# A change to a kernel

A Trainium2 kernel in raw Bass for eight cores. Each change is traced through the code before it is run; then its result is given, and at the end why.

## The inputs

From the reference program:

~~~python
kernel_name = 'mk_recurrent_d1_jaxref_2048_2eecd5'
~~~

The reference program's inputs, by name, type and shape, before any split over the cores:

~~~text
L0_attn_x: float32 [8, 2048, 2048]
L0_attn_cache_k: float32 [2, 4096, 4, 1, 128]
L0_attn_cache_v: float32 [2, 4096, 4, 1, 128]
L0_attn_wqkv: float32 [3072, 2048]
L0_attn_wo: float32 [2048, 2048]
L0_attn_norm_w: float32 [2048]
L0_ffn_w_gate: float32 [8192, 2048]
L0_ffn_w_up: float32 [8192, 2048]
L0_ffn_w_down: float32 [2048, 8192]
L0_ffn_ln_weight: float32 [8192]
~~~

## The kernel

This version passes the check below. Parts that the changes do not touch are left out, as marked.

~~~python
from contextlib import ExitStack
import numpy as np
import ml_dtypes
import concourse.bass as bass
import concourse.mybir as mybir
from concourse.bass_utils import run_bass_kernel_spmd
F32 = mybir.dt.float32
BF16 = mybir.dt.bfloat16
I16 = mybir.dt.int16
F16 = mybir.dt.float16
F8 = mybir.dt.float8e4
ALU = mybir.AluOpType
# ... lines 13 to 15 left out
S = 2048
D = 2048
# ... lines 18 to 21 left out
NKV = 4
NT = S // 128
NF = D // 128
# ... lines 25 to 35 left out
HPI2 = float(np.float32(np.pi / 2 - np.float64(np.float32(np.pi / 2))))
SINMAX = 3.141592502593994
# ... lines 38 to 44 stand in the diff
           ("A", 3), ("V", 3), ("B", 3), ("C", 3), ("X", 3)]
    start = {4 + 3 * k: 4 + k for k in range(6)} | {24 + 5 * k: 10 + k for k in range(6)}
    k = 0
    for i in range(3, len(UNITS) + 3):
        if i < len(UNITS):
            seq.append(("mm", i))
        for back, what in ((3, "C"), (3, "X"), (2, "B"), (1, "V"), (0, "A")):
# ... lines 52 to 63 left out
def att_schedule(k):
    seq = [("sc", 0)]
    slots = {0: [("onA", 0)], 1: [("onB", 0), ("onA", 1)], 2: [("ot", 0), ("onB", 1), ("onA", 2)],
             3: [("ot", 1), ("onB", 2), ("onA", 3)], 4: [("ot", 2), ("onB", 3)], 5: [("ot", 3)]}
    many = (1, 1, 1, 2, 1, 1, 2, 1, 1, 2, 1, 2)
    for hh in range(4 * NH):
        qb, h = divmod(hh, NH)
        if hh + 1 < 4 * NH:
            seq.append(("sc", hh + 1))
        if qb > 0:
# ... lines 74 to 80 stand in the diff
                    k += 1
        seq.append(("pv", hh))
    seq += [("piece", i) for i in range(k, 128)]
# ... lines 84 to 90 stand in the diff
ATT = att_schedule(NPQ)
# ... lines 92 to 106 stand in the diff
def unit_evictions(i):
    return sum(UNITS[n][1] < 5 for n in range(i + 1)), sum(UNITS[n][1] == 5 for n in range(i + 1))
# ... lines 109 to 115 left out
def quad_pieces(q):
# ... lines 117 to 120 left out
    elif 56 <= q < 120:
# ... lines 122 to 127 left out
PNO = {p: n for n, p in enumerate(PIECES)}
# ... lines 129 to 134 stand in the diff
        self.n = 0
class Chain:
    def __init__(self, eng, own):
        self.eng, self.own, self.last = eng, own, None
    def wait(self):
        if self.last is not None:
            self.eng.wait_ge(self.last.h, self.last.n)
    def done(self, inst, sem=None):
        sem = sem or self.own
        inst.then_inc(sem.h, 1)
        sem.n += 1
# ... lines 146 to 153 stand in the diff
    "dsum dtot dtm dwsc d8 d8_st0 d8_st1 "
    "hvar hrr hsp dw_in0 dw_in1 dw_in2 dw_in3 dw_in4 dw_in5 dw_in6 dw_in7 dw_in8 hr_in hb htm htev dm gsil "
# ... lines 156 to 164 stand in the diff
HS, SG0, D8, CI, SB, LNW, SG1 = 28672, 31744, 92288, 194688, 198784, 204928, 206976
DWO = [f * 2048 for f in range(14)] + [XA[i // 7] + (i % 7) * 2048 for i in range(50)]
HF, HR, HI, HB, XR, SA, GO = 153728, WP, 194688, 186496, 198784, 202880, 204928
ARENA = 208064
EARLY = 204928
def build_program():
    nc = bass.Bass("TRN2", target_bir_lowering=False)
    def dram(name, shape, dt, kind):
        return nc.dram_tensor(name, shape, dt, kind=kind).ap()
# ... lines 174 to 179 left out
    normw_d = dram("normw", [1, D], F32, "ExternalInput")
    lnw_d = dram("lnw", [1, DI], F32, "ExternalInput")
# ... lines 182 to 184 left out
    tpos_np = (ii[:, None] + 128 * np.arange(NT)[None, :]).astype(np.float32)
    ident_d = nc.inline_tensor(np.eye(128, dtype=ml_dtypes.bfloat16), "identc").ap()
    neg_d = nc.inline_tensor(neg_np, "negc").ap()
# ... lines 188 to 195 stand in the diff
    def small(name, cols, dt=F32):
        return nc.alloc_sbuf_tensor(name, [128, cols], dt).ap()
    ident = small("ident", 128, BF16)
    onesq = small("onesq", 128)
    names = "c_ax c_ag c_au o_ssq o_r o_ax o_sp o_t1 o_t2 h_ss h_mx h_r h_ax h_sp h_t1 h_t2 h_ad".split()
    stat = {n: small(n, NT) for n in names}
    o_inv = small("o_inv", 4)
    hss = small("hss", NT * NB)
# ... lines 204 to 207 left out
    def st(name, i):
        return stat[name][:, i:i + 1]
    arena = nc.alloc_sbuf_tensor("arena", [128, ARENA // 2], BF16)
    places = {}
    def at(name, off, cols, dt):
        key = (name, off, cols)
        if key not in places:
            a = arena.ap()[:, off // 2:off // 2 + cols * (4 if dt == F32 else 1 if dt == F8 else 2) // 2]
            places[key] = a if dt == BF16 else a.bitcast(dt)
        return places[key]
# ... lines 218 to 225 left out
    def vdst(t):
        return at("v", VT + t * 1032, 516, BF16).rearrange("p (g n) -> p g n", n=129)[:, :, 0:128]
# ... lines 228 to 231 left out
    def fp(k):
        return at("fp", FP[k % 4], 1024, F32)
    def xt(t):
# ... lines 235 to 244 stand in the diff
        return at("ob", OB + (qb % 2) * 16384 + j * 4096, n, BF16)
    def xa(p, i, f=0, n=128):
        return at("xa", XA[p] + i * 2048 + f * 256, n, BF16 if i < 3 else F16)
    def wb(nb, i, f=0, n=512):
        return at("wb", WB[nb % 2] + i * 4096 + f * 512, n, F8)
    def hs(k):
        return at("hs", HS + (k % 3) * 1024, 512, BF16)
    def sb(i):
        return at("sb", SB + i * 2048, 512, F32)
    def unit(k):
        q, i = divmod(k, 2)
# ... lines 256 to 258 left out
    banks = [nc.alloc_psum_tensor(f"bank{i}", [128, 512], F32) if i >= 4 else None for i in range(8)]
# ... lines 260 to 272 stand in the diff
    def psrc(p):
        if p[0] == "w":
            _, nb, j, r = p
            return (wg_d, wu_d)[r % 2][nb][:, ((r // 2) * 4 + j) * 1024:((r // 2) * 4 + j + 1) * 1024]
        return wd_d[p[1] // 2][:, (p[1] % 2) * 1024:(p[1] % 2 + 1) * 1024]
    def sync_program(e, s):
# ... lines 279 to 281 left out
            e.dma_start(wp(k), wsrc(k)).then_inc(s[f"pc_in{k % 2}"].h, 16)
# ... lines 283 to 289 stand in the diff
                e.wait_ge(s["ci"].h, cis)
                if sums:
# ... lines 292 to 300 stand in the diff
                        dw_d[:, f0:f1, :]).then_inc(s[f"dw_in{g}"].h, 16)
        load_x(0)
        load_x(1)
        e.dma_start(ident, ident_d).then_inc(s["c_ident"].h, 16)
        e.dma_start(freq, bass.AP(freq_d.tensor, 0, [[0, 128], [1, 64]])).then_inc(s["c_freq"].h, 16)
        e.dma_start(tpos, tpos_d).then_inc(s["c_tpos"].h, 16)
# ... lines 307 to 341 stand in the diff
                k = item[1] // 4
                e.wait_ge(s["scm"].h, fills_before(4 * k + 4))
                load_q(k + 3)
            elif item[0] == "piece":
# ... lines 346 to 348 left out
                    load_piece(item[1] + 2)
# ... lines 350 to 355 stand in the diff
                e.wait_ge(s["woe"].h, wo_n + 1)
# ... lines 357 to 363 stand in the diff
                        load_xa(p)
            elif item[0] == "first" and item[1] + 4 < 16:
# ... lines 366 to 368 left out
        e.wait_ge(s["wom"].h, 64)
# ... lines 370 to 396 left out
        for i in range(3):
            e.wait_ge(s[f"h_st{i}"].h, (NB * NT - i + 2) // 3 * 16)
        for i in range(4):
            e.wait_ge(s[f"sa_st{i}"].h, 16 * 16)
        e.wait_ge(s["ci"].h, len(CNO))
        e.wait_ge(s["hsq"].h, NB * NT)
# ... lines 403 to 409 left out
        for i in range(2):
            e.wait_ge(s[f"out_st{i}"].h, NT * 2 * 16)
# ... lines 412 to 415 left out
    def finish(e, s, t):
        for n in range(4):
# ... lines 418 to 428 left out
            if k == NT * 4 - 1:
                for z in (k - 1, k):
                    e.wait_ge(s["osum"].h, z + 1)
                    e.dma_start(out_d[t * 128:(t + 1) * 128, (z % 4) * 512:(z % 4 + 1) * 512],
# ... lines 433 to 439 stand in the diff
                            wqkvT_d[hf * 1024:(hf + 1) * 1024, COLS[m]:COLS[m] + 512].rearrange(
                                "(c p) n -> p c n", p=128)).then_inc(s[f"wq_in{k % 2}"].h, 16)
# ... lines 442 to 463 stand in the diff
                            woT_d[hf * 1024:(hf + 1) * 1024, o * 512:(o + 1) * 512].rearrange(
# ... lines 465 to 467 left out
        def load_lnw(nb):
            if nb >= 2:
                e.wait_ge(s["hln"].h, (nb - 1) * NT)
# ... lines 471 to 477 left out
        for q in range(1, NQD - 7):
# ... lines 479 to 485 left out
            if p % 2 == 0:
# ... lines 487 to 489 left out
                differ("t1", nb, j, 3, 5, 0)
            else:
                e.wait_ge(s["t1"].h, 4 * nb + j + 1)
# ... lines 493 to 496 left out
                    differ("t4", nb, 3, 6, 1, 4)
# ... lines 498 to 545 stand in the diff
            if item[0] == "sc":
# ... lines 547 to 558 stand in the diff
                        dst = (n % 2) * 2 + half
                        if cc < 0:
                            mm = e.matmul(bank(dst), kT(g, c), qT, start=True, stop=True)
                        else:
                            e.matmul(bank(dst, cc * 128, 512 - cc * 128), kT(g, c), qT[:, cc * 128:512],
                                     start=True, stop=True)
                            mm = e.matmul(bank(dst, cc * 128, 128), ident, neg, start=False, stop=True,
                                          skip_group_check=True)
                    mm.then_inc(s["scm"].h, 1)
            elif item[0] == "pv":
                hh = item[1]
                qb, h = divmod(hh, NH)
# ... lines 571 to 576 stand in the diff
                        last = 4 * qb + j
                        for c in range(last + 1):
# ... lines 579 to 602 stand in the diff
                                  at("wo", WO + (k % 2) * 16384 + f * 1024, 512, BF16),
                                  start=(f == 0), stop=(f == NF - 1))
                mm.then_inc(s["wom"].h, 1)
                wo_n += 1
                if wo_n == 48:
                    e.wait_ge(s["wsum"].h, 1)
# ... lines 609 to 615 stand in the diff
                mm = e.matmul(bank(dst), xa(p, a, f), wb(nb, b, f), start=(start and f == 0), stop=(f == 7),
                              skip_group_check=not start)
            mm.then_inc(s["prod"].h, 1)
        for q in range(NQD + 1):
            nb, p = divmod(q, 8)
            x, y, w = q % 2, 2 + q % 2, 4 + q % 2
            if q < NQD:
                if nb == 0:
                    e.wait_ge(s[f"xa_in{p}"].h, 48)
# ... lines 625 to 640 left out
            if q < NQD:
# ... lines 642 to 645 left out
                if p == 0:
                    e.wait_ge(s["t1"].h, 4 * (nb + 1))
# ... lines 648 to 654 left out
            if q == 55:
                e.wait_ge(s["dtot"].h, 1)
                e.matmul(bank(6, 0, 1), onesq, wtot[:, 2:3], start=True, stop=True).then_inc(s["dtm"].h, 1)
        e.wait_ge(s["si1"].h, NQD)
        e.wait_ge(s["si0"].h, NQD)
        e.wait_ge(s["hprod"].h, NB * NT)
        e.wait_ge(s["hsq"].h, NB * NT)
        e.wait_ge(s["dwsc"].h, 1)
        def turn(t, b):
# ... lines 664 to 667 left out
            for i in range(8):
                mm = e.transpose(banks[6 + n % 2].ap().bitcast(BF16)[:, i * 128:(i + 1) * 128],
                                 at("hb", HB + ((b // 2) % 2) * 4096 + ((b % 2) * 8 + i) * 256, 128, BF16), ident)
            mm.then_inc(s["htm"].h, 1)
        for b in range(8):
            turn(0, b)
        for t in range(NT):
            e.wait_ge(s["htev"].h, 8 * (t + 1))
            for half in range(2):
                if t > 0:
                    e.wait_ge(s["gsil"].h, (t - 1) * 4 + half * 2 + 2)
                for f in range(NI):
                    if t == 0 and half == 0 and f in (0, 14, 21, 28, 35, 42, 49, 56, 63):
                        e.wait_ge(s[f"dw_in{max(f // 7 - 1, 0)}"].h, 16)
                    for n in range(2):
                        mm = e.matmul(bank(half * 2 + n), at("hf", HF + (t % 2) * 16384 + f * 256, 128, BF16),
# ... lines 684 to 686 left out
                mm.then_inc(s["dm"].h, 1)
    def vector_program(v, s):
# ... lines 689 to 698 left out
        def tables():
# ... lines 700 to 708 left out
            for half in range(2):
# ... lines 710 to 721 left out
                c.done(v.tensor_scalar(r[half], r[half], SINMAX, -SINMAX, ALU.min, ALU.max), s["red"])
            stab = at("st", ST, 2048, F32).rearrange("p (t n) -> p t n", n=128)
# ... lines 724 to 726 left out
        def scale_tables(t):
            ct, stb = at("ct", CT + t * 256, 64, F32), at("st", ST + t * 512, 128, F32)
# ... lines 729 to 740 stand in the diff
                t = item[1]
                v.wait_ge(s[f"x_in{t % 2}"].h, (t // 2 + 1) * 16)
                c.done(v.reduce_max(st("c_max", t), xt(t), axis=AX.X))
                c.done(v.tensor_reduce(st("c_min", t), xt(t), axis=AX.X, op=ALU.min))
            elif what == "V":
                t = item[1]
                m, t1 = st("c_m", t), st("c_t1", t)
                v.wait_ge(s["xs"].h, t + 1)
# ... lines 749 to 757 left out
            elif what == "B":
                t = item[1]
                m, r, t1, t2 = st("c_m", t), st("c_r", t), st("c_t1", t), st("c_t2", t)
                v.wait_ge(s["rr"].h, t + 1)
# ... lines 762 to 771 left out
                c.done(v.tensor_scalar(st("c_sp", t), t2, 127.0, r, ALU.mult, ALU.mult))
                c.wait()
                c.done(v.tensor_scalar(st("c_bp", t), m, st("c_sp", t), -1.0, ALU.mult, ALU.mult), s["spb"])
                ax = st("c_ax", t)
                c.done(v.tensor_single_scalar(ax, t1, INV127, ALU.mult))
                if t > 0:
                    scale_tables(t)
# ... lines 779 to 791 stand in the diff
                if m == 5:
                    continue
                n = unit_evictions(i)[0]
                t2 = at("rt2", RT, 512, F32)
                t1 = at("rt1", RT + 2048, 512, F32).rearrange("p (h k n) -> p h k n", k=2, n=64)
# ... lines 797 to 829 stand in the diff
            src = at("ci", CI + (n % 2) * 2048, 1024, I16)
            if p[0] == "w":
                _, nb, j, r = p
                if nb >= 2 and j + r == 0:
                    v.wait_ge(s["prod"].h, MADE[("P3", 8 * nb - 9)])
                dst, sem = wb(nb, (0, 5, 1, 2)[r], 2 * j, 1024), s["tern"]
            else:
# ... lines 837 to 839 left out
                dst, sem = at("d8", D8 + (i % 2) * 1024, 1024, F8), s["d8"]
            c.wait()
            c.done(v.tensor_scalar(dst, src, 1.0, -1.0, ALU.min, ALU.max, saturate=False), sem)
# ... lines 843 to 846 left out
        def sums(p):
            a11, a12, a22 = (xa(p, i, 0, 1024) for i in range(3))
            s1, s2, s3, s4 = (xa(p, i, 0, 1024) for i in range(3, 7))
            a21 = at("a21", XA[p] + 6 * 2048, 1024, BF16)
            v.wait_ge(s[f"xa_in{p}"].h, 48)
            c.done(v.tensor_tensor(s1, a21, a22, ALU.add), s["asum"])
            c.done(v.tensor_tensor(s3, a11, a21, ALU.subtract), s["asum"])
            c.wait()
# ... lines 855 to 862 stand in the diff
            if what == "pv":
                hh = item[1]
                qb, h = divmod(hh, NH)
                for jp in range(2):
                    inv = o_inv[:, 2 * jp:2 * jp + 2]
                    b = bank(4 + jp)
                    v.wait_ge(s["pvm"].h, 2 * hh + jp + 1)
                    c.wait()
                    c.done(v.reciprocal(inv, bass.AP(b.tensor, b.offset + 128, [b.ap[0], [129, 2]])))
                    dst = ob(qb, 2 * jp, 4096).rearrange("p (j n) -> p j n", n=2048)[:, :, h * 128:(h + 1) * 128]
# ... lines 873 to 876 left out
            elif what == "piece" and item[1] % 2:
                k = item[1]
                v.wait_ge(s["pc_in1"].h, (k // 2 + 1) * 16)
                c.done(v.reduce_sum(wacc[:, k:k + 1], wp(k), axis=AX.X, apply_absolute_value=True), s["pcv"])
            elif what == "onA":
                _, qb, j = item
# ... lines 883 to 885 left out
                v.wait_ge(s["osq"].h, n + 1)
# ... lines 887 to 891 left out
            elif what == "onB":
                _, qb, j = item
                n = qb * 4 + j
                r, t1, t2 = st("o_r", n), st("o_t1", n), st("o_t2", n)
                v.wait_ge(s["orr"].h, n + 1)
                small_rsqrt(r, t2, t1)
                c.wait()
                c.done(v.tensor_scalar(t1, st("o_sp", n), r, 1e-5, ALU.mult, ALU.max))
                c.wait()
                c.done(v.tensor_single_scalar(st("o_ax", n), t1, INV127, ALU.mult))
                c.done(v.reciprocal(t2, t1))
                c.wait()
# ... lines 904 to 919 stand in the diff
                if r == 1:
                    differ("t1", 0, j, 3, 5, 0)
                elif r == 3:
# ... lines 923 to 925 left out
            elif what == "sums":
                sums(item[1])
            elif what == "wo":
                _, qb, o, j = item
                v.wait_ge(s["wom"].h, wo_n + 1)
# ... lines 931 to 937 stand in the diff
                        sem, count = summed(k)
                        v.wait_ge(s[sem].h, count)
                    c.done(v.reduce_sum(wtot[:, 0:2], wacc.rearrange("p (w n) -> p w n", n=64), axis=AX.X), s["wsum"])
                    v.wait_ge(s["wtm"].h, 1)
                    c.wait()
                    c.done(v.tensor_scalar(wsc[:, 0:2], bank(6, 0, 2), 1.0 / NEL, 1e-5, ALU.mult, ALU.max))
# ... lines 944 to 966 left out
        v.wait_ge(s["wom"].h, 64)
# ... lines 968 to 1012 left out
        r, t1, t2 = stat["h_r"], stat["h_t1"], stat["h_t2"]
# ... lines 1014 to 1062 left out
        for t in range(NT):
# ... lines 1064 to 1070 left out
            if t + 1 < NT:
                for q in range(2, 4):
                    quantize(t + 1, q)
                    turned(t + 1, 2 * q)
# ... lines 1075 to 1081 stand in the diff
            a.wait_ge(s[f"pc_in{k % 2}"].h, (k // 2 + 1) * 16)
            c.done(a.activation(wp(k), wp(k), ACT.Abs, accum_out=wacc[:, k:k + 1]), s["pc"])
        def round_piece(p):
            n, k = PNO[p], CNO[p]
            a.wait_ge(s[f"fp_in{n % 4}"].h, (n // 4 + 1) * 16)
            if k >= 2:
                prior = [x for x, z in CNO.items() if z < k - 1]
                nw = sum(x[0] == "w" for x in prior)
                a.wait_ge(s["tern"].h, nw)
                if k - 1 - nw:
                    a.wait_ge(s["d8"].h, k - 1 - nw)
            sc = wsc[:, 5:6] if p[0] == "d" else wsc[:, 2 + p[3] % 2:3 + p[3] % 2]
            c.done(a.activation(at("ci", CI + (k % 2) * 2048, 1024, I16), fp(n), ACT.Copy, scale=sc), s["ci"])
        def sum_down(p):
            n = PNO[p]
            a.wait_ge(s[f"fp_in{n % 4}"].h, (n // 4 + 1) * 16)
            c.done(a.activation(fp(n), fp(n), ACT.Abs, accum_out=dacc[:, p[1]:p[1] + 1]), s["dsum"])
        for item in QKV:
            what = item[0]
            if what == "A":
                t = item[1]
                a.wait_ge(s[f"x_in{t % 2}"].h, (t // 2 + 1) * 16)
                if t > 0:
                    a.wait_ge(s["xb"].h, t)
# ... lines 1106 to 1108 left out
            elif what == "V":
                t = item[1]
                a.wait_ge(s["var"].h, t + 1)
# ... lines 1112 to 1114 left out
            elif what == "tab":
                for half in range(2):
                    a.wait_ge(s["red"].h, half + 1)
                    src = at("ared", TMP + 6144 + half * 4096, 1024, F32)
                    if half == 0:
                        dst = at("st", ST, 2048, F32).rearrange("p (t n) -> p t n", n=128)[:, :, 0:64]
                        src = src.rearrange("p (t n) -> p t n", n=64)
                    else:
                        dst = at("ctall", CT, 1024, F32)
                    c.done(a.activation(dst, src, ACT.Sin), s["sin"])
            elif what == "B":
                t = item[1]
                a.wait_ge(s["spb"].h, t + 1)
                c.wait()
                c.done(a.activation(at("xi", XI, 2048, I16), xt(t), ACT.Identity, bias=st("c_bp", t),
                                    scale=st("c_sp", t)), s["xi"])
            elif what == "rope":
                i = item[1]
                t, m = UNITS[i]
# ... lines 1134 to 1148 stand in the diff
                hh = item[1]
                qb, h = divmod(hh, NH)
                if hh >= 2:
                    a.wait_ge(s["pvm"].h, 2 * (hh - 1))
                for fill in range(2 * qb + 2):
                    n = fills_before(hh) + fill
                    a.wait_ge(s["scm"].h, n + 1)
# ... lines 1156 to 1171 left out
            elif what == "onA":
                _, qb, j = item
                n = qb * 4 + j
                a.wait_ge(s["pve"].h, 32 * (qb + 1))
                c.wait()
                c.done(a.activation(at("sq", SQ, D, BF16), ob(qb, j), ACT.Square, accum_out=st("o_ssq", n)), s["osq"])
                a.wait_ge(s["ovar"].h, n + 1)
# ... lines 1179 to 1191 left out
        def silu(i, q, src):
            c.done(a.activation(at("sg", (SG0, SG1)[i], 512, BF16), src, ACT.Silu,
                                scale=st("c_ag", 2 * (q % 8) + i)), s[f"si{i}"])
# ... lines 1195 to 1202 left out
        a.wait_ge(s["wom"].h, 64)
# ... lines 1204 to 1278 left out
~~~

## The check

Each version is built for the chip and then run in the instruction-level simulator with its race detector on. The run must end, and the outputs must be finite and agree with the reference within bounds. A version can fail by a data race, a semaphore race, a deadlock, NaN or inf, wrong values, a read of memory that it has not written, or a refusal by the build. The simulator fills memory that was never written with NaN and refuses most reads of bytes that still belong to an earlier tile.

## Change 1, to the kernel above

~~~diff
--- before.py
+++ after.py
@@ -38,7 +38,13 @@
 NEL = float(D * DI)
 GROUPS = ((0, 1, 2, 3), (4, 5, 6, 7, 8, 9), (10, 11, 12, 13, 14, 15))
 GROUP_OF = {t: g for g, ts in enumerate(GROUPS) for t in ts}
-UNITS = [(t, m) for ts in GROUPS for m in range(6) for t in ts]
+MORDER = ((0, 1, 2, 3, 4, 5), (4, 5, 0, 1, 2, 3), (2, 3, 0, 1, 4, 5))
+UNITS = [(t, m) for ts, ms in zip(GROUPS, MORDER) for m in ms for t in ts]
+WLOADS = [(g, m) for g in range(3) for m in MORDER[g][0 if g == 0 else 2:]]
+WLOAD = {(g, m): max(i for i, (z, n) in enumerate(WLOADS) if n == m and z <= g) for g in range(3) for m in range(6)}
+OORDER = ((0, 1, 2, 3), (2, 3, 0, 1), (0, 1, 2, 3), (2, 3, 0, 1))
+OLOADS = [(qb, o) for qb in range(4) for o in OORDER[qb][0 if qb == 0 else 2:]]
+OLOAD = {(qb, o): max(i for i, (z, n) in enumerate(OLOADS) if n == o and z <= qb) for qb in range(4) for o in range(4)}
 def qkv_schedule():
     seq = [("A", 0), ("V", 0), ("B", 0), ("C", 0), ("X", 0), ("mm", 0), ("A", 1), ("V", 1), ("tab",),
            ("B", 1), ("C", 1), ("X", 1), ("mm", 1), ("A", 2), ("V", 2), ("B", 2), ("C", 2), ("X", 2), ("mm", 2),
@@ -74,7 +80,7 @@
             seq += [(what, qb - 1, j) for what, j in slots.get(h, [])]
             if h >= 4:
                 first = sum(many[:h - 4])
-                seq += [("wo", qb - 1, n // 4, n % 4) for n in range(first, first + many[h - 4])]
+                seq += [("wo", qb - 1, OORDER[qb - 1][n // 4], n % 4) for n in range(first, first + many[h - 4])]
             for _ in range(2):
                 if k < 128:
                     seq.append(("piece", k))
@@ -84,7 +90,7 @@
     seq += [("onA", 3, 0), ("onA", 3, 1), ("onB", 3, 0), ("ot", 3, 0), ("onA", 3, 2), ("onB", 3, 1), ("ot", 3, 1),
             ("onA", 3, 3), ("onB", 3, 2), ("ot", 3, 2), ("onB", 3, 3), ("ot", 3, 3)]
     for n in range(16):
-        seq += [("wo", 3, n // 4, n % 4), ("first", n)]
+        seq += [("wo", 3, OORDER[3][n // 4], n % 4), ("first", n)]
     seq += [("sums", p) for p in range(4)]
     return seq
 QKV, NPQ = qkv_schedule()
@@ -92,15 +98,6 @@
 def summed(k):
     odd = sum(i % 2 for i in range(NPQ, k + 1))
     return ("pcv", odd) if k >= NPQ and k % 2 else ("pc", k + 1 - odd)
-BATCH = {}
-for _item in QKV + ATT:
-    if _item[0] in ("X", "ot"):
-        for _half in range(2):
-            BATCH[_item + (_half,)] = len(BATCH)
-    elif _item[0] == "tp":
-        BATCH[_item] = len(BATCH)
-NBATCH = len(BATCH)
-NBATCH_QKV = sum(k[0] in ("X", "tp") for k in BATCH)
 def fills_before(hh):
     qb, h = divmod(hh, NH)
     return sum(NH * (2 * b + 2) for b in range(qb)) + h * (2 * qb + 2)
@@ -129,6 +126,9 @@
 CNO = {p: n for n, p in enumerate(p for p in PIECES if p[0] != "s")}
 def pieces_done(n):
     return sum(p[0] != "s" for p in PIECES[:n]), sum(p[0] == "s" for p in PIECES[:n])
+def stored(g, i):
+    last = unit_evictions(max(n for n, (t, m) in enumerate(UNITS) if GROUP_OF[t] == g))[0]
+    return sum(n % 8 == i for n in range(1, last + 1))
 class Sem:
     def __init__(self, handle):
         self.h = handle
@@ -146,8 +146,9 @@
         self.last = sem
 SEMS = (
     "dve act c_ident c_neg c_norm c_freq c_tpos red sin tab vset "
-    "x_in0 x_in1 xs var rr spb xi xb tmm tev xf_st wq_in0 wq_in1 mm evq evv rot qs_st0 qs_st1 "
-    "pc_in0 pc_in1 pc pcv qh_in0 qh_in1 qh_in2 scm ex pvm pve osq ovar orr oxi oq wo_in0 wo_in1 wom woe "
+    "x_in0 x_in1 xs var rr spb xi xb xT0 xT1 xq_st0 xq_st1 wq_in0 wq_in1 mm evq evv rot kT_in "
+    "rq_st0 rq_st1 rq_st2 rq_st3 rq_st4 rq_st5 rq_st6 rq_st7 "
+    "pc_in0 pc_in1 pc pcv qh_in0 qh_in1 qh_in2 scm ex pvm pve osq ovar orr oxi oq oT0 oT1 wo_in0 wo_in1 wom woe "
     "sa_st0 sa_st1 sa_st2 sa_st3 wsum wtm wsc "
     "xa_in0 xa_in1 xa_in2 xa_in3 xa_in4 xa_in5 xa_in6 xa_in7 asum fp_in0 fp_in1 fp_in2 fp_in3 ci tern t1 t2 t3 t4 "
     "prod cp1 cp2 cp3 si0 si1 g0 u1 u0 hprod hsq hln h_st0 h_st1 h_st2 lnw_in0 lnw_in1 "
@@ -156,9 +157,10 @@
     "xr_in0 xr_in1 sa_in0 sa_in1 osum out_st0 out_st1"
 ).split()
 KT, VT, WP = 0, 16384, 32896
-XF, WQ, XT, XI, XB, QS, RT, RQ, CT, ST = 49280, 114816, 147584, 163968, 168064, 172160, 184448, 188544, 191616, 195712
+XF, WQ, XT, XI, XB, RQ, RT, CT, ST = 49280, 114816, 147584, 163968, 168064, 176256, 184448, 191616, 195712
 TMP = 131200
-PR, QH, OB, QOF, WO, OI, QO, SQ, SAS, NRM = 49280, 82048, 94336, 127104, 143488, 176256, 180352, 184448, 188544, 200704
+QH, PR, OB, QOF, WO, OI, SQ, SAS, NRM = 49280, 61568, 94336, 127104, 143488, 176256, 184448, 188544, 200704
+QO = [180352, 192640]
 XA = [49280 + p * 14336 for p in range(3)] + [94336 + p * 14336 for p in range(5)]
 WB = [0, 166016]
 FP = [WP, WP + 4096, WP + 8192, WP + 12288]
@@ -188,8 +190,8 @@
     freq_d = nc.inline_tensor(freq_np, "freqc").ap()
     tpos_d = nc.inline_tensor(tpos_np, "tposc").ap()
     out_d = dram("out", [S, D], F32, "ExternalOutput")
-    xf_d = dram("xf", [NT, 128, D], BF16, "Internal")
-    qT_d = dram("qT", [4, 128, 4, S], BF16, "Internal")
+    xq_d = dram("xq", [S, D], BF16, "Internal")
+    qk_d = dram("qk", [S, 2560], BF16, "Internal")
     sA_d = dram("sA", [S, D], BF16, "Internal")
     h_d = dram("h", [NT, 128, DI], BF16, "Internal")
     dw_d = dram("dw", [128, NI, D], F8, "Internal")
@@ -235,10 +237,12 @@
         return at("xt", XT + (t % 2) * 8192, 2048, F32)
     def xf(t, f):
         return at("xf", XF + t * 4096 + f * 256, 128, BF16)
+    def xb(t):
+        return at("xbt", XB + (t % 2) * 4096, 2048, BF16)
     def wq(k, f):
         return at("wq", WQ + (k % 2) * 16384 + f * 1024, 512, BF16)
     def rq(i):
-        return at("rq", RQ + (i % 3) * 1024, 512, BF16)
+        return at("rq", RQ + (i % 8) * 1024, 512, BF16)
     def prob(hh, c, c0, n):
         return at("pr", PR + (hh % 2) * 16384 + c * 1024 + c0 * 2, n, BF16)
     def ob(qb, j, n=2048):
@@ -260,13 +264,9 @@
     quad = nc.alloc_psum_tensor("quad", [128, 2048], F32)
     def bank(i, c0=0, n=512):
         return banks[i].ap()[:, c0:c0 + n] if i >= 4 else quad.ap()[:, i * 512 + c0:i * 512 + c0 + n]
-    def tbank(b):
-        i = 6 + b % 2 if b < NBATCH_QKV else 7
-        return banks[i].ap().bitcast(BF16)
     def swapped(b):
         return bass.AP(b.tensor, b.offset + 64, [b.ap[0], [128, 4], [-64, 2], [1, 64]])
     COLS = [0, 512, 1024, 1536, 2048, 2560]
-    GM = [(g, m) for g in range(3) for m in range(6)]
     def wsrc(k):
         w, i = divmod(k, 64)
         return (wg_d, wu_d)[w][i // 4][:, (i % 4) * 2048:(i % 4 + 1) * 2048]
@@ -283,7 +283,14 @@
         def load_q(k):
             qb, hg = divmod(k, 4)
             dst = at("qh", QH + (k % 3) * 4096, 2048, BF16).rearrange("p (h n) -> p h n", n=512)
-            e.dma_start(dst, qT_d[hg][:, :, qb * 512:(qb + 1) * 512]).then_inc(s[f"qh_in{k % 3}"].h, 16)
+            e.dma_start_transpose(dst, qk_d[qb * 512:(qb + 1) * 512, hg * 512:(hg + 1) * 512]).then_inc(
+                s[f"qh_in{k % 3}"].h, 16)
+        def load_k(g):
+            for i in range(8):
+                e.wait_ge(s[f"rq_st{i}"].h, stored(g, i) * 16)
+            t0, t1 = GROUPS[g][0], GROUPS[g][-1] + 1
+            dst = at("kTall", KT, NKV * S, BF16).rearrange("p (h n) -> p h n", n=S)[:, :, t0 * 128:t1 * 128]
+            e.dma_start_transpose(dst, qk_d[t0 * 128:t1 * 128, 2048:2560]).then_inc(s["kT_in"].h, 16)
         def load_fp(n):
             if n >= 4:
                 cis, sums = pieces_done(n - 3)
@@ -292,9 +299,10 @@
                     e.wait_ge(s["dsum"].h, sums)
             e.dma_start(fp(n), psrc(PIECES[n])).then_inc(s[f"fp_in{n % 4}"].h, 16)
         def load_xa(p):
-            for dst, src in ((xa(p, 0, 0, 2048), xf_d[2 * p]), (xa(p, 2, 0, 1024), xf_d[2 * p + 1][:, 1024:2048]),
-                             (at("a21", XA[p] + 6 * 2048, 1024, BF16), xf_d[2 * p + 1][:, 0:1024])):
-                e.dma_start(dst, src).then_inc(s[f"xa_in{p}"].h, 16)
+            r0, r1, r2 = 256 * p, 256 * p + 128, 256 * p + 256
+            for dst, src in ((xa(p, 0, 0, 2048), xq_d[r0:r1, :]), (xa(p, 2, 0, 1024), xq_d[r1:r2, 1024:2048]),
+                             (at("a21", XA[p] + 6 * 2048, 1024, BF16), xq_d[r1:r2, 0:1024])):
+                e.dma_start_transpose(dst.rearrange("p (f n) -> p f n", n=128), src).then_inc(s[f"xa_in{p}"].h, 16)
         def load_dw(g):
             f0, f1 = (0, 14) if g == 0 else (7 * g + 7, min(7 * g + 14, NI))
             e.dma_start(at("dwg", DWO[f0], (f1 - f0) * D, F8).rearrange("p (f n) -> p f n", n=D),
@@ -307,35 +315,35 @@
         e.dma_start(neg, neg_d).then_inc(s["c_neg"].h, 16)
         load_piece(0)
         load_piece(1)
-        stores = 0
         for item in QKV:
             if item[0] == "B" and item[1] + 2 < NT:
                 e.wait_ge(s["xi"].h, item[1] + 1)
                 load_x(item[1] + 2)
             elif item[0] == "X":
                 t = item[1]
-                e.wait_ge(s["tev"].h, BATCH[item + (1,)] + 1)
-                e.dma_start(xf_d[t], at("xft", XF + t * 4096, 2048, BF16)).then_inc(s["xf_st"].h, 16)
+                e.wait_ge(s["xb"].h, t + 1)
+                e.dma_start_transpose(at("xft", XF + t * 4096, 2048, BF16).rearrange("p (f n) -> p f n", n=128),
+                                      xb(t)).then_inc(s[f"xT{t % 2}"].h, 16)
+                e.dma_start(xq_d[t * 128:(t + 1) * 128, :], xb(t)).then_inc(s[f"xq_st{t % 2}"].h, 16)
             elif item[0] == "tp":
-                t, m = UNITS[item[1]]
-                ts = GROUPS[GROUP_OF[t]]
-                if m < 4 and t == ts[-1]:
-                    n = len(ts) * 128
-                    e.wait_ge(s["tev"].h, BATCH[item] + 1)
-                    src = at("qs", QS + (stores % 2) * 6144, 4 * n, BF16).rearrange("p (h n) -> p h n", n=n)
-                    e.dma_start(qT_d[m][:, :, ts[0] * 128:ts[0] * 128 + n], src).then_inc(
-                        s[f"qs_st{stores % 2}"].h, 16)
-                    stores += 1
+                i = item[1]
+                t, m = UNITS[i]
+                n = unit_evictions(i)[0]
+                e.wait_ge(s["rot"].h, n)
+                e.dma_start(qk_d[t * 128:(t + 1) * 128, m * 512:(m + 1) * 512], rq(n)).then_inc(
+                    s[f"rq_st{n % 8}"].h, 16)
+                for g in range(2):
+                    if i == 24 + 36 * g + 14:
+                        load_k(g)
+                        if g == 0:
+                            e.wait_ge(s["mm"].h, 24)
+                            for k in range(3):
+                                load_q(k)
             elif item[0] == "piece":
                 sem, count = summed(item[1])
                 e.wait_ge(s[sem].h, count)
                 load_piece(item[1] + 2)
-        for i in range(2):
-            e.wait_ge(s[f"qs_st{i}"].h, 6 * 16)
-        e.wait_ge(s["xf_st"].h, NT * 16)
-        e.wait_ge(s["mm"].h, len(UNITS))
-        for k in range(3):
-            load_q(k)
+        load_k(2)
         wo_n = 0
         for item in ATT:
             if item[0] == "pv" and item[1] % 4 == 3 and item[1] // 4 + 3 < 16:
@@ -350,6 +358,16 @@
                 elif item[1] == 127:
                     for n in range(4):
                         load_fp(n)
+            elif item[0] == "ot":
+                _, qb, j = item
+                n = qb * 4 + j
+                e.wait_ge(s["oq"].h, n + 1)
+                if j == 0:
+                    e.wait_ge(s["mm"].h, len(UNITS))
+                    if qb > 0:
+                        e.wait_ge(s["wom"].h, 16 * qb)
+                e.dma_start_transpose(at("qoft", QOF + j * 4096, 2048, BF16).rearrange("p (f n) -> p f n", n=128),
+                                      at("qot", QO[n % 2], D, BF16)).then_inc(s[f"oT{n % 2}"].h, 16)
             elif item[0] == "wo":
                 _, qb, o, j = item
                 t = qb * 4 + j
@@ -357,7 +375,9 @@
                 e.dma_start(sA_d[t * 128:(t + 1) * 128, o * 512:(o + 1) * 512],
                             at("sas", SAS + (wo_n % 4) * 1024, 512, BF16)).then_inc(s[f"sa_st{wo_n % 4}"].h, 16)
                 wo_n += 1
-                if item[1:] == (3, 0, 0):
+                if wo_n == 49:
+                    for i in range(2):
+                        e.wait_ge(s[f"xq_st{i}"].h, NT // 2 * 16)
                     e.wait_ge(s["pvm"].h, 128)
                     e.wait_ge(s["pve"].h, 128)
                     for p in range(4):
@@ -433,7 +453,7 @@
                                 at("xr", XR + (z % 2) * 2048, 512, F32)).then_inc(s[f"out_st{z % 2}"].h, 16)
     def gpsimd_program(e, s):
         def load_wq(k):
-            m = GM[k][1]
+            m = WLOADS[k][1]
             dst = at("wqb", WQ + (k % 2) * 16384, NF * 512, BF16).rearrange("p (c n) -> p c n", n=512)
             for hf in range(2):
                 e.dma_start(dst[:, hf * 8:hf * 8 + 8, :],
@@ -442,22 +462,16 @@
         load_wq(0)
         e.wait_ge(s["tab"].h, 1)
         load_wq(1)
-        done = 0
-        for k in range(2, len(GM)):
-            done += len(GROUPS[GM[k - 2][0]])
-            e.wait_ge(s["mm"].h, done)
+        for k in range(2, len(WLOADS)):
+            e.wait_ge(s["mm"].h, max(i for i, (t, m) in enumerate(UNITS) if WLOAD[GROUP_OF[t], m] == k - 2) + 1)
             load_wq(k)
         e.wait_ge(s["mm"].h, len(UNITS))
-        for i in range(2):
-            e.wait_ge(s[f"qs_st{i}"].h, 6 * 16)
-        e.wait_ge(s["tmm"].h, NBATCH_QKV)
-        e.wait_ge(s["tev"].h, NBATCH_QKV)
+        e.wait_ge(s["evq"].h, unit_evictions(len(UNITS) - 1)[0])
         e.dma_start(at("nrm", NRM, D, BF16), bass.AP(normw_d.tensor, 0, [[0, 128], [1, D]])).then_inc(
             s["c_norm"].h, 16)
-        for k in range(16):
+        for k, (qb, o) in enumerate(OLOADS):
             if k >= 2:
-                e.wait_ge(s["wom"].h, 4 * (k - 1))
-            o = k % 4
+                e.wait_ge(s["wom"].h, max(16 * z + 4 * OORDER[z].index(n) for z, n in OLOAD if OLOAD[z, n] == k - 2) + 4)
             dst = at("wob", WO + (k % 2) * 16384, NF * 512, BF16).rearrange("p (c n) -> p c n", n=512)
             for hf in range(2):
                 e.dma_start(dst[:, hf * 8:hf * 8 + 8, :],
@@ -498,48 +512,24 @@
             if p == 4 and nb >= 2:
                 load_lnw(nb)
     def tensor_program(e, s):
-        def batch(b, srcs):
-            if b < NBATCH_QKV:
-                if b >= 2:
-                    e.wait_ge(s["tev"].h, b - 1)
+        def evicted(i):
+            nq, nv = unit_evictions(i)
+            if UNITS[i][1] < 5:
+                e.wait_ge(s["evq"].h, nq)
             else:
-                e.wait_ge(s["tev"].h, b)
-            for i, src in enumerate(srcs):
-                mm = e.transpose(tbank(b)[:, i * 128:(i + 1) * 128], src, ident)
-            mm.then_inc(s["tmm"].h, 1)
-        e.wait_ge(s["c_ident"].h, 16)
-        k = 0
+                e.wait_ge(s["evv"].h, nv)
         for item in QKV:
-            if item[0] == "X":
-                t = item[1]
-                e.wait_ge(s["xb"].h, t + 1)
-                for half in range(2):
-                    batch(BATCH[item + (half,)],
-                          [at("xb", XB + (half * 8 + i) * 256, 128, BF16) for i in range(8)])
-            elif item[0] == "mm":
+            if item[0] == "mm":
                 i = item[1]
                 t, m = UNITS[i]
-                g = GROUP_OF[t]
-                k = g * 6 + m
+                k = WLOAD[GROUP_OF[t], m]
                 e.wait_ge(s[f"wq_in{k % 2}"].h, (k // 2 + 1) * 32)
-                e.wait_ge(s["tev"].h, BATCH[("X", t, 1)] + 1)
-                if i >= 6:
-                    nq, nv = unit_evictions(i - 6)
-                    if UNITS[i - 6][1] < 5:
-                        e.wait_ge(s["evq"].h, nq)
-                    else:
-                        e.wait_ge(s["evv"].h, nv)
+                e.wait_ge(s[f"xT{t % 2}"].h, (t // 2 + 1) * 16)
+                if i >= 8:
+                    evicted(i - 8)
                 for f in range(NF):
-                    mm = e.matmul(bank(i % 6), xf(t, f), wq(k, f), start=(f == 0), stop=(f == NF - 1))
+                    mm = e.matmul(bank(i % 8), xf(t, f), wq(k, f), start=(f == 0), stop=(f == NF - 1))
                 mm.then_inc(s["mm"].h, 1)
-            elif item[0] == "tp":
-                i = item[1]
-                e.wait_ge(s["rot"].h, unit_evictions(i)[0])
-                batch(BATCH[item], [rq(unit_evictions(i)[0])[:, r * 128:(r + 1) * 128] for r in range(4)])
-        e.wait_ge(s["tev"].h, NBATCH_QKV)
-        nq, nv = unit_evictions(len(UNITS) - 1)
-        e.wait_ge(s["evq"].h, nq)
-        e.wait_ge(s["evv"].h, nv)
         e.wait_ge(s["c_neg"].h, 16)
         wo_n = 0
         for item in ATT:
@@ -547,12 +537,17 @@
                 hh = item[1]
                 qb, h = divmod(hh, NH)
                 g, k = h // 4, hh // 4
+                if h == 0:
+                    e.wait_ge(s["kT_in"].h, (1, 2, 3, 3)[qb] * 16)
                 e.wait_ge(s[f"qh_in{k % 3}"].h, (k // 3 + 1) * 16)
                 qT = at("qh", QH + (k % 3) * 4096 + (h % 4) * 1024, 512, BF16)
                 for fill in range(2 * qb + 2):
                     n = fills_before(hh) + fill
                     if n >= 2:
                         e.wait_ge(s["ex"].h, n - 1)
+                    else:
+                        evicted(88 + 2 * n)
+                        evicted(89 + 2 * n)
                     for half in range(2):
                         c = fill * 2 + half
                         cc = c - 4 * qb
@@ -571,6 +566,8 @@
                 g = h // 4
                 e.wait_ge(s["ex"].h, fills_before(hh + 1))
                 for jp in range(2):
+                    if hh == 0:
+                        evicted(92 + jp)
                     if hh > 0:
                         e.wait_ge(s["pve"].h, 2 * (hh - 1) + jp + 1)
                     for j in (2 * jp, 2 * jp + 1):
@@ -579,24 +576,21 @@
                             mm = e.matmul(bank(4 + jp, (j % 2) * 129, 129), prob(hh, c, j * 128, 128), v129(c, g),
                                           start=(c == 0), stop=(c == last))
                     mm.then_inc(s["pvm"].h, 1)
-            elif item[0] == "ot":
-                _, qb, j = item
-                e.wait_ge(s["oq"].h, qb * 4 + j + 1)
-                for half in range(2):
-                    batch(BATCH[item + (half,)],
-                          [at("qo", QO + (half * 8 + i) * 256, 128, BF16) for i in range(8)])
             elif item[0] == "wo":
                 _, qb, o, j = item
-                k = qb * 4 + o
+                k = OLOAD[qb, o]
+                if wo_n == 0:
+                    evicted(94)
+                    evicted(95)
                 if qb < 3:
-                    if wo_n > 0:
-                        e.wait_ge(s["woe"].h, wo_n)
-                    dst = 6
+                    if wo_n > 1:
+                        e.wait_ge(s["woe"].h, wo_n - 1)
+                    dst = 6 + wo_n % 2
                 else:
                     e.wait_ge(s["woe"].h, max(wo_n - 3, 48))
                     e.wait_ge(s["ex"].h, fills_before(64))
                     dst = wo_n % 4
-                e.wait_ge(s["tev"].h, BATCH[("ot", qb, j, 1)] + 1)
+                e.wait_ge(s[f"oT{j % 2}"].h, (2 * qb + j // 2 + 1) * 16)
                 e.wait_ge(s[f"wo_in{k % 2}"].h, (k // 2 + 1) * 32)
                 for f in range(NF):
                     mm = e.matmul(bank(dst), at("qof", QOF + j * 4096 + f * 256, 128, BF16),
@@ -609,7 +603,6 @@
                     e.wait_ge(s["woe"].h, 48)
                     e.matmul(bank(6, 0, 2), onesq, wtot[:, 0:2], start=True, stop=True).then_inc(s["wtm"].h, 1)
         e.wait_ge(s["woe"].h, 64)
-        e.wait_ge(s["tev"].h, NBATCH)
         def product(name, q, dst, a, b, start):
             nb, p = divmod(q, 8)
             for f in range(8):
@@ -729,12 +722,8 @@
             c.wait()
             c.done(v.tensor_scalar_mul(ct, ct, st("c_ax", t)))
             c.done(v.tensor_scalar_mul(stb, stb, st("c_ax", t)))
-        def evict(b, dst, n):
-            v.wait_ge(s["tmm"].h, b + 1)
-            c.done(v.tensor_copy(dst, tbank(b)[:, 0:n]), s["tev"])
         c.done(v.memset(onesq, 1.0))
         c.done(v.memset(at("vall", VT, NT * 516, BF16), 1.0), s["vset"])
-        stores = 0
         for item in QKV:
             what = item[0]
             if what == "A":
@@ -779,13 +768,10 @@
             elif what == "C":
                 t = item[1]
                 v.wait_ge(s["xi"].h, t + 1)
-                if t > 0:
-                    v.wait_ge(s["tmm"].h, BATCH[("X", t - 1, 1)] + 1)
-                c.done(v.tensor_copy(at("xbt", XB, 2048, BF16), at("xi", XI, 2048, I16)), s["xb"])
-            elif what == "X":
-                t = item[1]
-                for half in range(2):
-                    evict(BATCH[item + (half,)], at("xfh", XF + t * 4096 + half * 2048, 1024, BF16), 1024)
+                if t >= 2:
+                    v.wait_ge(s[f"xT{t % 2}"].h, (t // 2) * 16)
+                    v.wait_ge(s[f"xq_st{t % 2}"].h, (t // 2) * 16)
+                c.done(v.tensor_copy(xb(t), at("xi", XI, 2048, I16)), s["xb"])
             elif what == "rope":
                 i = item[1]
                 t, m = UNITS[i]
@@ -797,33 +783,17 @@
                 ct, stb = at("ct", CT + t * 256, 64, F32), at("st", ST + t * 512, 128, F32)
                 v.wait_ge(s["mm"].h, i + 1)
                 c.wait()
-                c.done(v.tensor_tensor(t1, bank(i % 6).rearrange("p (h k n) -> p h k n", k=2, n=64),
+                c.done(v.tensor_tensor(t1, bank(i % 8).rearrange("p (h k n) -> p h k n", k=2, n=64),
                                        bass.AP(ct.tensor, ct.offset, [ct.ap[0], [0, 4], [0, 2], [1, 64]]), ALU.mult))
                 c.done(v.tensor_tensor(t2.rearrange("p (h k n) -> p h k n", k=2, n=64),
-                                       bank(i % 6).rearrange("p (h k n) -> p h k n", k=2, n=64),
+                                       bank(i % 8).rearrange("p (h k n) -> p h k n", k=2, n=64),
                                        bass.AP(stb.tensor, stb.offset, [stb.ap[0], [0, 4], [64, 2], [1, 64]]),
                                        ALU.mult), s["evq"])
-                if n > 3:
-                    v.wait_ge(s["tmm"].h, BATCH[("tp", QROPE[n - 4])] + 1)
+                if n > 8:
+                    v.wait_ge(s[f"rq_st{n % 8}"].h, ((n - 1) // 8) * 16)
                 c.wait()
                 c.done(v.tensor_tensor(rq(n).rearrange("p (h k n) -> p h k n", k=2, n=64), t1, swapped(t2), ALU.add),
                        s["rot"])
-            elif what == "tp":
-                i = item[1]
-                t, m = UNITS[i]
-                ts = GROUPS[GROUP_OF[t]]
-                v.wait_ge(s["tmm"].h, BATCH[item] + 1)
-                src = tbank(BATCH[item])[:, 0:512].rearrange("p (h n) -> p h n", n=128)
-                if m == 4:
-                    dst = at("kTall", KT, NKV * S, BF16).rearrange("p (h n) -> p h n", n=S)[:, :, t * 128:(t + 1) * 128]
-                else:
-                    n = len(ts) * 128
-                    if t == ts[0] and stores >= 2:
-                        v.wait_ge(s[f"qs_st{stores % 2}"].h, (stores // 2) * 16)
-                    dst = at("qs", QS + (stores % 2) * 6144, 4 * n, BF16).rearrange("p (h n) -> p h n", n=n)[
-                        :, :, (t - ts[0]) * 128:(t - ts[0] + 1) * 128]
-                    stores += t == ts[-1]
-                c.done(v.tensor_copy(dst, src), s["tev"])
         def clip(p):
             n = CNO[p]
             v.wait_ge(s["ci"].h, n + 1)
@@ -855,8 +825,9 @@
             c.done(v.tensor_tensor(s2, s1, a11, ALU.subtract), s["asum"])
             c.wait()
             c.done(v.tensor_tensor(s4, a12, s2, ALU.subtract), s["asum"])
-        v.wait_ge(s["xf_st"].h, NT * 16)
         v.wait_ge(s["mm"].h, len(UNITS))
+        for i in range(8):
+            v.wait_ge(s[f"rq_st{i}"].h, 160)
         wo_n = 0
         for item in ATT:
             what = item[0]
@@ -904,16 +875,10 @@
                 c.done(v.tensor_scalar(st("o_sp", n), t2, 127.0, r, ALU.mult, ALU.mult))
                 c.wait()
                 c.done(v.tensor_scalar_mul(at("oi", OI, D, I16), ob(qb, j), st("o_sp", n)))
-                if n > 0:
-                    v.wait_ge(s["tmm"].h, BATCH[("ot", (n - 1) // 4, (n - 1) % 4, 1)] + 1)
-                c.wait()
-                c.done(v.tensor_copy(at("qot", QO, D, BF16), at("oi", OI, D, I16)), s["oq"])
-            elif what == "ot":
-                _, qb, j = item
-                if qb > 0 and j == 0:
-                    v.wait_ge(s["wom"].h, 16 * qb)
-                for half in range(2):
-                    evict(BATCH[item + (half,)], at("qofh", QOF + j * 4096 + half * 2048, 1024, BF16), 1024)
+                if n >= 2:
+                    v.wait_ge(s[f"oT{n % 2}"].h, (n // 2) * 16)
+                c.wait()
+                c.done(v.tensor_copy(at("qot", QO[n % 2], D, BF16), at("oi", OI, D, I16)), s["oq"])
             elif what == "first":
                 j, r = divmod(item[1], 4)
                 clip(FIRST[item[1]])
@@ -931,7 +896,7 @@
                 if wo_n >= 4:
                     v.wait_ge(s[f"sa_st{wo_n % 4}"].h, (wo_n // 4) * 16)
                 c.done(v.tensor_scalar_mul(at("sas", SAS + (wo_n % 4) * 1024, 512, BF16),
-                                           bank(6 if qb < 3 else wo_n % 4), st("o_ax", qb * 4 + j)), s["woe"])
+                                           bank(6 + wo_n % 2 if qb < 3 else wo_n % 4), st("o_ax", qb * 4 + j)), s["woe"])
                 wo_n += 1
                 if wo_n == 48:
                     for k in (126, 127):
@@ -1075,7 +1040,6 @@
                     turned(t + 1, 2 * q + 1)
             for n in range(2, 4):
                 combine(t, n)
-    QROPE = [i for i, (t, m) in enumerate(UNITS) if m < 5]
     def scalar_program(a, s):
         c = Chain(a, s["act"])
         def sum_piece(k):
@@ -1134,15 +1098,11 @@
                 if m == 5:
                     a.wait_ge(s["mm"].h, i + 1)
                     a.wait_ge(s["vset"].h, 1)
-                    c.done(a.activation(vdst(t), bank(i % 6).rearrange("p (g n) -> p g n", n=128), ACT.Copy,
+                    c.done(a.activation(vdst(t), bank(i % 8).rearrange("p (g n) -> p g n", n=128), ACT.Copy,
                                         scale=st("c_ax", t)), s["evv"])
             elif what == "piece":
                 sum_piece(item[1])
-        a.wait_ge(s["xf_st"].h, NT * 16)
         a.wait_ge(s["mm"].h, len(UNITS))
-        a.wait_ge(s["tev"].h, NBATCH_QKV)
-        for i in range(2):
-            a.wait_ge(s[f"qs_st{i}"].h, 6 * 16)
         for item in ATT:
             what = item[0]
             if what == "sc":
~~~

### Trace

**1. Hunks in order.**
- Unit order, `WLOADS`/`WLOAD`, `OORDER`/`OLOADS`/`OLOAD`: fewer weight loads, new load numbers.
- `BATCH` goes; `stored(g, i)` comes.
- Semaphores: `tmm tev xf_st qs_st*` go; `xT0/1 xq_st0/1 kT_in rq_st0..7 oT0/1` come.
- Map: `XB` 168064 (two slots), `RQ` 176256 (eight slots), `QH`, `PR`, and `QO = [180352, 192640]`.
- DRAM: `xq_d` and `qk_d` replace `xf_d` and `qT_d`.
- Sync: DMA transposes for xf, K, Q, qof and xa; plain stores of `xb` and `rq`.
- GpSimd: new load counts; waits on `qs_st`, `tmm` and `tev` go, and `evq` comes.
- Tensor: transposes go, eight banks rotate, `evicted` guards their reuse.
- Vector and Scalar: evictions go, slots are guarded by DMA counts, some waits go.

**2. Weight load numbers.** `WLOADS` has 6 + 4 + 4 = 14 entries: group 0 takes 0..5, group 1 loads m 0,1,2,3 as 6..9, group 2 loads m 0,1,4,5 as 10..13. Group 1 starts with m 4,5, which are loads 4,5 still in their slots; group 2 starts with m 2,3, loads 8,9. `load_wq(k)` waits for the last unit that uses k-2. `OLOADS` has 10: 0..3, then o 0,1 as 4,5, o 2,3 as 6,7, o 0,1 as 8,9. Load 4 replaces load 2, whose last use is (1,2); the wait is 16 + 0 + 4 = 20. Load 2 waits for 4. The counts agree.

**3. PSUM banks.** Unit i uses bank i % 8 after `evicted(i - 8)`. Units 88..95 end in banks 0..7. Scores fill 0 waits for 88 and 89, fill 1 for 90 and 91, `pv` for 92 and 93, the first `wo` for 94 and 95. Then `wo` alternates between banks 6 and 7 with `woe >= wo_n - 1`. The `wsum` matmul into bank 6 waits for `woe` 48. Closed.

**4. rq slots.** Store n posts on `rq_st{n % 8}`. For n = 9 Vector waits for 16 on slot 1, for n = 16 for 16 on slot 0, for n = 28 for 48 on slot 4. So store n-8 lands before rot n, and one store at most is in flight per semaphore. The total is 16 × 5 = 80, ten per slot, hence 160 at the end. `stored(0, 4)` counts n = 4, 12, 20, which is 48. This is sound.

**5. Shapes and streams of the transposes.** `xb(t)` [128, 2048] goes to [128, 16, 128]; K rows go from [512, 512] to [128, 4, 512] for group 0 and from [768, 512] to [128, 4, 768] for groups 1 and 2; Q goes from [512, 512] to [128, 4, 512]. All are bf16, into SBUF, and issued from sync alone. The Trainium skill's page on DMA warns of corruption only between two descriptor streams, and there is one here.

**6. xb slots within QKV.** "C" for t >= 2 waits for `xT{t % 2}` and `xq_st{t % 2}` at (t // 2) * 16. For t = 2 this is 16, for t = 15 it is 112. So tiles 0..13 are fully read before reuse. Tiles 14 and 15 have no later "C"; their stores reach 128 on each semaphore, and their reads must be covered elsewhere.

**7. Who waits for the stores of tiles 14 and 15 before those bytes are reused?** `XB` spans 168064 to 168064 + 8192 = 176256. `WO` = 143488; slot 0 is 143488..159872 and slot 1 is 159872..176256. Slot 1 covers both `xb` slots. GpSimd writes slot 1 at k = 1 of `for k, (qb, o) in enumerate(OLOADS)`, where `if k >= 2` skips the wait. Before that it has `e.wait_ge(s["mm"].h, len(UNITS))` and the wait for all of `evq`. The `mm` count implies the transposes, since Tensor waits for `xT`. Nothing there implies `e.dma_start(xq_d[...], xb(t))`, which posts only on `xq_st{t % 2}`.

The only wait that can see 128 is in sync at `wo_n == 49`, long after. Could a later completion stand in? The last rope waits for `rq_st` of stores issued after the xq store of tile 15, on the same queue. The skill's DMA page says completion is not FIFO per issuing engine and only the full count proves landing. So the read of `xb(14)`/`xb(15)` and the write of `wob` slot 1 are unordered. In the printed lines this is a data race.

**8. Other overlaps in attention.** `QH` 49280..61568 lies on xf tiles 0..2; the early `load_q` waits for `mm` 24, and group 0 owns those tiles. `OI` and `QO[0]` lie on `RQ`; Vector waits for 160 on each. `QOF` lies on `WQ`; sync waits for all of `mm`, then for `wom` 16·qb. `NRM` lies on `ST`; `evq` covers its last reads.

**9. QO[1] against CI.** `QO[1]` is 192640..196736; `CI` = 194688, whose slot 0 is 194688..196736. The upper half of `QO[1]` is `ci` slot 0. Vector writes `QO[1]` for n = 15 in onB(3,3), and the DMA reads it afterwards. Scalar's `round_piece` for k = 0 waits only for `fp_in0`, loaded at piece 127. `wsc` comes after `wo` 47, before the last onB items. Scalar's "first" branch is left out, so a wait there is not excluded; no printed line orders the two. This is a second likely data race.

**10. kT_in.** Three loads share it; Tensor waits for 16 at qb = 0, after all QKV matmuls, when `load_k(1)` and `load_k(2)` may be issued. Nothing waits for load 0 before load 1 is issued. The DMA page warns that two DMAs in flight on one semaphore can fill each other's count. So the wait for 16 can be met by different increments: a semaphore race of the same phase.

**11. oT and wo.** `QO[n % 2]` is refilled after `oT{n % 2}` reaches (n // 2) * 16; `wo` waits for (2·qb + j // 2 + 1) * 16. For qb 3, j 3 that is 128, which matches eight transposes. No cycle appears among these waits.

**12. Weighing.** The reuse of the last two `xb` slots by the wo weights lacks any wait for `xq_st` and is on every schedule unordered. The `QO[1]`/`CI` overlap adds a second memory conflict, later and partly behind unseen lines. The shared `kT_in` is the rival and is met at nearly the same moment. Two separate memory conflicts favour a data race as the forecast.

Verdict before the run: it fails with a data race (chance of passing: 14 in 100).

### Result

The version failed with a data race.

~~~text
RaceCondition: Single-core race (core 0)
WRITE(arena) without proper synchronization with prior op READ(arena) that updates oT1 to 112, but this WRITE only waited on oT1 >= 96. The prior op is SDMA packets on HWDGE queue of SP (qSPDynamicHW) engines 0,1,2,3,4,5,6,7,8,9,10,11,12,13,14,15 (#344 on engine 0).
Prior Instruction I-735 :  SP DmaTransposeAnt out=[dt.bfloat16@arena_set+65600:[[104032, 128], [128, 16], [1, 128]]] in=[dt.bfloat16@arena_set+96320:[[104032, 128], [1, 2048]]] tile_src_rows=16 tile_src_cols=128  update:S[oT1]+=16
Current Instruction I-34697 : ACT Activation out=[dt.int16@arena_set+97344:[[104032, 128], [1, 1024]]] in=[dt.float32@arena_set+8224:[[52016, 128], [1, 1024]], 0, dt.float32@wsc_set+2:[[8, 128], [1, 1]], 0] func=ActivationFunctionType.Copy  update:S[ci]++1
~~~

## Trying a fix

Step 9 names the pair. `arena_set+97344` is byte 194688, `ci` slot 0; `+96320` is 192640, `QO[1]`. `oT1` 112 is the transpose of n = 13; the 96 is what onB for n = 13 awaits. `round_piece` must await 128, covering n = 15 too.

~~~diff
--- before.py
+++ after.py
@@ -1049,4 +1049,6 @@
             n, k = PNO[p], CNO[p]
             a.wait_ge(s[f"fp_in{n % 4}"].h, (n // 4 + 1) * 16)
+            if k == 0:
+                a.wait_ge(s["oT1"].h, NT // 2 * 16)
             if k >= 2:
                 prior = [x for x, z in CNO.items() if z < k - 1]
~~~

The eighth `oT1` transpose brings 128. It follows Vector's write of n = 15, so the wait orders that write and every read of `QO[1]` before `ci`. Scalar's knowledge of 96 suggests that it has passed onA(3, 3), so Vector and sync can reach 128 without it; a cycle is unlikely. Step 7's reads precede later 16-engine `rq` stores in each ring, and their counts are awaited. A hidden later overlap is the main risk. Chance of passing: 80 in 100.

The patched version passed the check.

The run confirms that Scalar's wait for 128 closes the `QO[1]`/`ci` pair; the patched version was not run on a chip. The patch cures the overlap in time and gives up rounding of the early pieces beside the last odd transpose. "`round_piece` must await 128" is too strong: a free place for the early `ci` slots would also do. The forecast's reading of Scalar's position guesses at the left-out "first" branch. Steps 7 and 10 got no patch.

## Why change 1 failed

Two buffers that share bytes need an order between the last access of one and the first write of the other. The change put `QO[1]` on `ci` slot 0, and Scalar's first write of that slot in `round_piece` was ordered after neither Vector's last write of `QO[1]` nor the last two transposes that read it. The Trainium skill's page on DMA adds that the full completion count shows the transfer done. Before the change `QO` was one slot at 180352..184448, clear of `CI`. A chip could transpose overwritten activations; not run.

The trace in hindsight. The forecast was right, but it led with another pair: step 9 found the reported overlap and ranked it second, naming n = 15 where the message has n = 13.

Step 7, "Nothing there implies", is likely false. `evq` 80 follows rot 79, which waits for `rq_st7` >= 144, store 71, issued after tile 15's xq store if the left-out order of "tp" holds. Within one ring a later packet's write comes after an earlier packet's read, so with both stores on the same 16 engines that count covers the reads of `xb`. Step 12's "on every schedule unordered" is then false too.

Step 10's "a semaphore race" is likely false, and so is its "Nothing waits for load 0". Before it issues load 1, `load_k(1)` waits on every `rq_st` for stores up to n = 50. If the left-out order of "tp" holds, these include stores issued after load 0. The skill's page on DMA says that a semaphore increment lands only after every earlier write of its engine. So, with load 0 and those stores on the same 16 engines, load 1's increments come after load 0's. An increment that the wait for 16 did not count is safe when it is ordered after the ones that the wait counted. Load 2 follows load 1 in the same way.

The patched version passed with no new wait on `xq_st` and with `kT_in` still shared, so the check found no fault in step 7's pair or in step 10's semaphore. Step 9 rested partly on left-out lines.

To carry over. When a change adds or moves a slot of an arena buffer, compare its byte range with every buffer live in that phase and in the phases on either side. Where two overlap, check that the first write of the later one is ordered after the last access of the earlier one, a DMA's read included.
